# A change to a kernel

A Trainium2 kernel in raw Bass. Each change is traced through the code before it is run; then its result is given, and at the end why.

## The inputs

From the reference program:

~~~python
kernel_name = 'mk_macaron_d1_jaxref_r8_ea59f0'
~~~

The reference program's inputs, by name, type and shape:

~~~text
L0_attn_hidden_states: float32 [8, 256, 256]
L0_attn_in_proj_w: float32 [1408, 256]
L0_attn_conv_w: float32 [512, 1, 4]
L0_attn_conv_b: float32 [512]
L0_attn_dt_proj_w: float32 [512, 128]
L0_attn_dt_proj_b: float32 [512]
L0_attn_A_log: float32 [512, 16]
L0_attn_D_param: float32 [512]
L0_attn_out_proj_w: float32 [256, 512]
L0_attn_ln1_w: float32 [256]
L0_attn_ln2_w: float32 [256]
L0_attn_gate_w: float32 [1024, 256]
L0_attn_up_w: float32 [1024, 256]
L0_attn_down_w: float32 [256, 1024]
L0_ffn_gate_w: float32 [256, 32]
L0_ffn_wg: float32 [32, 256, 96]
L0_ffn_wu: float32 [32, 256, 96]
L0_ffn_wd: float32 [32, 96, 256]
L0_ffn_sg: float32 [256, 192]
L0_ffn_su: float32 [256, 192]
L0_ffn_sd: float32 [192, 256]
~~~

## The kernel

This version passes the check below. Parts that the changes do not touch are left out, as marked.

~~~python
import concourse.bass as bass
from concourse import mybir
from contextlib import ExitStack
P = 128
SEQ, BATCH, DM = 256, 8, 256
KC = DM // P
EXPERTS, FEXP, TOPK, FSH = 32, 96, 6, 192
DI, NST, DXB, RANK, TAPS = 512, 16, 128, 128, 4
JC = DI // P
INTER = 1024
EPS = 1e-5
# ... lines 12 to 17 stand in the diff
PAIRS = NST // 2
# ... lines 19 to 29 stand in the diff
    "store": {"x2_free": 16},
    "store_own": {"x2_free": 16},
    **{f"mg{i}": {"load_paced": 1, f"mlp_gu{i}": 16} for i in range(MSLOTS)},
    **{f"md{i}": {"load_paced": 1, f"mlp_down{i}": 16} for i in range(MSLOTS)},
# ... lines 34 to 53 left out
    "down": {"down_done": 1},
    "end": {"residual": KC},
    "r0": {"r_base": 1},
    "carry": {"carried": 1},
    "n1c": {"side_filled": 1},
# ... lines 59 to 64 stand in the diff
    **{f"rq{i}": {"routing": links} for i, links in enumerate(ROUTE)},
    "rt2": {"side_filled": 1, "comb_ready": 1},
    "z": {"side_filled": 1, "z_tanh": 1},
    "zm": {"z_done": 1},
    "x": {"side_filled": 1},
# ... lines 70 to 80 left out
    "sp_x": {"dtx": 1},
    "y0": {"y_init": 2},
    "ub": {"b_filled": 1, "decay": 2, "driven": 1},
    **{name: {"c_filled": 1, "scanned": 1, "read_out": 1, "y_sum": sums}
       for name, sums in (("unit_first", 0), ("unit", 1), ("unit_last", 3))},
# ... lines 86 to 104 stand in the diff
        return f"{item[0][:2]}{item[1] % MSLOTS}"
    if item[0] == "u" and item[2] == FFN_CHUNKS - 1:
        return "u_last"
    if item[0] == "sl":
        return f"sl_{item[1] // 2}"
    if item[0] == "unit":
        return {0: "unit_first", PAIRS - 1: "unit_last"}.get(item[1] % PAIRS, "unit")
    return item[0]
def ring_at(unit):
    return (unit[2] * UNITS + unit[1]) % 3
def sums_of(u):
    return {0: 0, PAIRS - 1: 3}.get(u % PAIRS, 1)
# ... lines 117 to 122 stand in the diff
    out = []
    for u in range(begin, end):
        j, p = u // PAIRS, u % PAIRS
        out += [("ub", u, item), ("unit", u, item)]
        out += [("yz", j - 1)] if p == 2 and j else []
    return out
def front(half, when):
    if half:
        return [("b_rest",), ("x", 1, when), ("xc", 1, when), ("xd", 1, when), ("dt", 1, when), ("xt", 1, when),
                ("sp", 1, when), ("xm", 1, when), ("split", 2, when), ("sr", 2, when), ("sp_dt", 1, when),
                ("sl", 2, when), ("z", 1, when), ("zm", 1, when), ("sp_x", 1, when), ("y0", 1, when)]
    return [("split", 0, when), ("sr", 0, when), ("x", 0, when), ("xc", 0, when), ("xd", 0, when), ("sl", 0, when),
            ("dt", 0, when), ("xt", 0, when), ("sp", 0, when), ("xm", 0, when), ("split", 1, when), ("sr", 1, when),
            ("sp_dt", 0, when), ("sl", 1, when), ("z", 0, when), ("zm", 0, when), ("sp_x", 0, when),
            ("y0", 0, when)]
def after(items, new, *befores):
    at = max(items.index(b) for b in befores) + 1
# ... lines 140 to 145 left out
        if it in done:
# ... lines 147 to 158 left out
        if fills and it[0] in ENDS:
            open_for[(ENDS[it[0]],) + it[1:]] = 0
    for it in items:
# ... lines 162 to 165 left out
OWN_SLOT = {BATCH - 1: "f1", BATCH: "f2", BATCH + 1: "f1"}
# ... lines 167 to 170 left out
def place(t, slot):
    if slot == "f2":
        return slice(SEQ, 2 * SEQ), slice(0, SEQ)
    half = half_of(t)
# ... lines 175 to 177 left out
def items_of(t):
# ... lines 179 to 182 left out
    own = OWN_SLOT.get(t)
    next_front = 1 <= t < BATCH
# ... lines 185 to 192 left out
    ln2 = norm("ln2") + routing("f2") if mlp and not own else []
# ... lines 194 to 199 left out
    if t == 0:
        early = [it for call in ("f1", "f2") for it in routing(call, ("early",)) + [("rt2", call)]]
        at = ff.index(("cmb", "ff", 0))
        return near(fetches + hand + merge(ff[:at], early, WEIGHT) +
                    merge(ff[at:-TAIL], ln1, WEIGHT) + ahead + ff[-TAIL:])
    chain = []
    if own:
        chain = (norm("ln2a") + routing("f1") if own == "f1" else norm("ln2") + routing("f2")) + [
            ("rt2", own), ("hx", own)]
# ... lines 209 to 222 stand in the diff
    if not mlp:
        out = fetches + hand + merge(ff[:-TAIL], light, weight) + ahead + ff[-TAIL:]
    elif own:
# ... lines 226 to 231 left out
    if next_front:
        at = out.index
        assert at(("fetch",)) < at(("n1", "lnA")) and at(("ub", UNITS // 2, t - 1)) < at(("split", 0, "next"))
        assert at(("yz", 1)) < min(at(("xc", 0, "next")), at(("z", 0, "next")))
    if ln2:
        assert out.index(("end", "mlp")) < out.index(("n1", "ln2"))
# ... lines 238 to 281 stand in the diff
    def starts(items):
        at, out = 0.0, []
        for it in items:
            out.append(at)
            at += length.get(it, length.get(it[0], 0.1))
        return [x / at for x in out]
    both = [(x, 0, i, it) for i, (x, it) in enumerate(zip(starts(heavy), heavy))]
    both += [(x, 1, i, it) for i, (x, it) in enumerate(zip(starts(light), light))]
    return [b[3] for b in sorted(both, key=lambda b: b[:3])]
# ... lines 291 to 304 left out
def ffn_items(t):
# ... lines 306 to 309 left out
    for p in range(FFN_CHUNKS + DLAG):
        now, before = p < FFN_CHUNKS, 1 <= p <= FFN_CHUNKS
# ... lines 312 to 316 left out
        out += [("down", "ff", p - DLAG)] if p >= DLAG else []
        out += [("by_g", "ff", p), ("u", "ff", p)] if now else []
        if late and p == 2:
# ... lines 320 to 327 stand in the diff
            out += [("wln", p % WSLOTS)]
    if t < BATCH - 1:
        out += [("end", "f1" if t == 0 else "f1n")]
# ... lines 331 to 336 left out
    if t in OWN_SLOT:
        out += [("end", "f2a")]
# ... lines 339 to 349 stand in the diff
    for it in items:
        light = it[0] in LAG
        if held is not None and (light or left == 0):
            out.append(held)
            held = None
        if light and LAG[it[0]]:
            held, left = it, LAG[it[0]]
        else:
            out.append(it)
# ... lines 359 to 365 stand in the diff
             "dt": [("dt_pre", 4)], "ub": [("scanned", 1)],
             **{name: [("read_out", 1)] for name in ("unit_first", "unit", "unit_last")},
             "outp": [("mixed", 2)]},
# ... lines 369 to 373 left out
class Ledger:
    def __init__(self, steps, turns, loop_at):
        self.steps, self.loop_at = steps, loop_at
        self.before, self.base = [], []
        self.uses = {pool: [] for pool in USES}
        total = dict(STARTS)
        for n, items in enumerate(steps):
            self.base.append(dict(total))
            local, at, mine = {}, {it: {} for it in items}, {pool: [] for pool in USES}
# ... lines 383 to 402 left out
def macaron_kernel(nc, d):
# ... lines 404 to 411 left out
    with ctx:
        def sb(name, shape, dt=F32):
            return ctx.enter_context(nc.sbuf_tensor(name, shape, dt))
# ... lines 415 to 420 stand in the diff
        PROJ = 2 * DI + DI + DXB + RANK
        w_in = sb("w_in", [P, KC, PROJ])
        w_dt = sb("w_dt", [P, DI])
        w_out = sb("w_out", [P, JC, DM])
        vecs = sb("vecs", [P, JC, 3 + TAPS])
        lnw = sb("lnw", [P, 2, KC])
# ... lines 427 to 432 stand in the diff
        sel_b = sb("sel_b", [PARTS * 32, NST * P], BF16)
        sel_c = sb("sel_c", [PARTS * 32, 4 * P], BF16)
# ... lines 435 to 437 left out
        hn = sb("hn", [P, KC, SEQ])
        hn_next = sb("hn_next", [P, KC, SEQ])
# ... lines 440 to 442 left out
        xc = {"f1": sb("xc_f1", [P, KC, SEQ]),
              "f2": sb("xc_f2", [P, KC, SEQ])}
# ... lines 445 to 458 stand in the diff
        dts = sb("dts", [P, JC, SEQ])
        dtx = sb("dtx", [P, JC, SEQ])
        y = xs
        rn = sb("rn", [P, KC, SEQ])
# ... lines 463 to 475 left out
        rows = nc.dram_tensor("rows", [3, P, PARTS, 2, SEQ], BF16, kind="Internal").ap()
# ... lines 477 to 487 left out
        side = [bank(f"side{i}") for i in range(SIDES)]
        names = sorted({s for g in GROWS.values() for s in g})
        sem = {s: ctx.enter_context(nc.semaphore(s)) for s in names}
# ... lines 491 to 497 left out
        zeroed = ctx.enter_context(nc.semaphore("zeroed"))
        SLICES = [(0, 2), (2, 8), (8, 16), (16, FFN_CHUNKS)]
        block = ctx.enter_context(nc.Block())
        class Step:
# ... lines 502 to 511 left out
            def count(self, s, item, k, back=0):
                return self.value(s, led.base[self.n].get(s, 0) + self.at[item].get(s, 0) + k - back)
            def prior(self, s):
                v = led.base[self.n].get(s, 0)
                return self.value(s, v) if v else None
# ... lines 517 to 519 left out
            def side_of(self, item, w=0):
                return side[self.use("side", item, w) % SIDES]
# ... lines 522 to 536 left out
        def walk(eng, do, late=False):
            for n, items in enumerate(steps):
                items = late_order(items) if late else items
# ... lines 540 to 553 left out
        def _(sp):
# ... lines 555 to 558 left out
            def do(s, it):
                if it[0] == "load":
                    if it[1]:
                        sp.wait_ge(sem["centered"], s.count("centered", ("nc", "ln1"), 1))
                    elif (least := s.prior("centered")) is not None:
                        sp.wait_ge(sem["centered"], least)
                    sp.dma_start(xin[:], d["x"][NORMED_IN[s.t()][it[1]]]).then_inc(sem["x_loaded"], 16)
                    if s.n == 0 and it[1] == 0:
                        for name, t in (("w_router", w_router), ("vecs", vecs), ("lnw", lnw),
                                        ("a_log", a_neg)):
                            sp.dma_start(t[:], d[name]).then_inc(w_small, 16)
                        for name, t in (("ident", ident), ("sel_e", sel_e), ("sel_b", sel_b),
# ... lines 571 to 580 stand in the diff
                    if c == FFN_CHUNKS - 4:
                        for name, t in (("w_in", w_in), ("w_dt", w_dt), ("w_out", w_out)):
                            sp.dma_start(t[:], d[name]).then_inc(w_mamba, 16)
                if it[0] == "keep_w":
# ... lines 585 to 590 stand in the diff
                    before = c - WSLOTS if it[0] == "wl" else last_in(i)
                    if before == FFN_CHUNKS - 1:
# ... lines 593 to 595 left out
                    if s.n <= 2:
                        sp.wait_ge(sem[f"w_kept{i}"], 16 * (last_in(i) // WSLOTS + 1))
                    sp.dma_start(wr[i][:].bitcast(F32), w_halves[c]).then_inc(sem[f"w_back{i}"], 16)
                if it[0] == "sl":
# ... lines 600 to 604 left out
                    for a in range(PARTS):
                        src = rows[i].rearrange("(q r) a h s -> a r q h s", q=4)[a]
                        to = slice(32 * a, 32 * a + 32)
                        if i == 0:
                            dst, src = bst[to, 0:2, :], src[:, 0:2, 0, :]
                        else:
                            dst = cst[to, :, 2 * (i - 1):2 * i, :]
                        sp.dma_start(dst, src).then_inc(sem[f"stacked_{i // 2}"], 16)
                if it[0] == "b_rest":
                    if (least := s.prior("b_filled")) is not None:
                        sp.wait_ge(sem["b_filled"], least)
                    for a in range(PARTS):
                        src = rows[0].rearrange("(q r) a h s -> a r q h s", q=4)[a]
# ... lines 618 to 623 left out
                if it[0] == "fetch":
                    sp.wait_ge(sem["r_base"], s.count("r_base", ("r0",), 1))
                    stored = "b_stored" if s.t() in (1, 3, 5) else "a_stored"
# ... lines 627 to 651 left out
        def _(pe):
            mm = nc.tensor.matmul
            pe.wait_ge(w_mean, 16)
            first_mamba = [True]
            def glu_half(s, it, half):
# ... lines 657 to 660 left out
                for k in range(KC):
                    mm(out, w[:, 0, half, k, :], x_hi[:, k, a:b], start=(k == 0), stop=False)
                    mm(out, w[:, 0, half, k, :], x_lo[:, k, a:b], start=False, stop=False)
                    last = mm(out, w[:, 1, half, k, :], x_hi[:, k, a:b], start=False,
                              stop=(k == KC - 1))
                return last
            def do(s, it):
                kind = it[0]
                if kind == "g":
# ... lines 670 to 675 left out
                    if ("ws", c) in s.at:
                        pe.wait_ge(sem["w_split"], s.count("w_split", ("ws", c), 1))
                    elif c < WSLOTS:
                        pe.wait_ge(sem[back], s.prior(back))
# ... lines 680 to 684 left out
                elif kind == "u" and it[2] < FFN_CHUNKS - 1:
                    for over, least in s.last_use("gub", it):
                        pe.wait_ge(sem[over], least)
                    glu_half(s, it, 1).then_inc(sem["u_filled"], 1)
# ... lines 689 to 695 stand in the diff
                    else:
                        pe.wait_ge(sem[landed], s.count(landed, ("mg", c), 16))
                    for over, least in s.last_use("gub", it):
                        pe.wait_ge(sem[over], least)
# ... lines 700 to 707 stand in the diff
                    a, b = spans[s.n]
                    if c == 0:
                        for call in ("f1", "f2"):
                            if ("rt2", call) in s.at:
# ... lines 712 to 716 left out
                elif kind == "down":
# ... lines 718 to 740 left out
                    for k in range(KC):
                        w = wm_down[c % MSLOTS][:, k, :] if mlp else w_down[0:r, c, k * P:(k + 1) * P]
                        last = mm(acc[k][:, a:b], w, h[0:r, a:b], start=(c == 0),
                                  stop=(c == (MLP_CHUNKS if mlp else FFN_CHUNKS) - 1))
                    last.then_inc(sem["down_done"], 1)
                elif kind_of(it) == "n1c":
                    src = {"ln1": xin, "ln1b": xin, "lnA": x1, "lnO": x1, "ln2": x2, "ln2a": x2}[it[1]]
# ... lines 748 to 758 left out
                    for k in range(KC):
                        last = mm(s.side_of(it)[:, 0:SEQ], mean_w[:], src[:, k, :],
                                  start=(k == 0), stop=(k == KC - 1))
                    last.then_inc(sem["side_filled"], 1)
# ... lines 763 to 769 left out
                    last.then_inc(sem["side_filled"], 1)
# ... lines 771 to 773 left out
                    pe.wait_ge(sem["normed"], s.count("normed", it, 0))
# ... lines 775 to 782 left out
                    last.then_inc(sem["side_filled"], 1)
# ... lines 784 to 794 left out
                    last.then_inc(sem["side_filled"], 1)
                elif kind in ("z", "x", "split"):
                    if kind == "split" and it[1] == 0:
                        rms = "rms1" if it[2] == "next" else "rmsO"
                        pe.wait_ge(sem["normed"], s.count("normed", ("nm", rms), KC))
# ... lines 800 to 805 left out
                    at = {"z": 2 * it[1] * P, "x": DI + 2 * it[1] * P,
                          "split": 2 * DI + 2 * it[1] * P}[kind]
                    for h in range(2):
                        for k in range(KC):
                            last = mm(b[:, h * SEQ:(h + 1) * SEQ],
                                      w_in[:, k, at + h * P:at + (h + 1) * P], rn[:, k, :],
                                      start=(k == 0), stop=(k == KC - 1))
                    last.then_inc(sem["side_filled"], 1)
                elif kind == "dt":
# ... lines 815 to 818 left out
                    for h in range(2):
                        j = 2 * it[1] + h
                        last = mm(b[:, h * SEQ:(h + 1) * SEQ], w_dt[:, j * P:(j + 1) * P], dtr[:],
                                  start=True, stop=True)
                    last.then_inc(sem["side_filled"], 1)
                elif kind in ("ub", "unit"):
# ... lines 825 to 832 left out
                    for h in range(2):
                        n = 2 * p + h
                        if kind == "ub":
                            last = mm(b[:, h * SEQ:(h + 1) * SEQ], sel_b[:, n * P:(n + 1) * P],
                                      bst[:, j, :], start=True, stop=True)
                        else:
                            last = mm(b[:, h * SEQ:(h + 1) * SEQ], sel_c[:, (n % 4) * P:(n % 4 + 1) * P],
                                      cst[:, n // 4, j, :], start=True, stop=True)
                    last.then_inc(sem["b_filled" if kind == "ub" else "c_filled"], 1)
                elif kind == "outp":
                    pe.wait_ge(sem["y_gated"], s.count("y_gated", ("yz", JC - 1), 1))
# ... lines 844 to 846 left out
                    for k in range(KC):
                        for j in range(JC):
                            last = mm(b[:, k * SEQ:(k + 1) * SEQ], w_out[:, j, k * P:(k + 1) * P],
                                      yg[:, j, :], start=(j == 0), stop=(j == JC - 1))
                    last.then_inc(sem["side_filled"], 1)
            walk(pe, do)
        @block.scalar
        def _(act):
            A = nc.scalar.activation
            act.wait_ge(w_small, 16 * 4)
            A(a_neg[:], a_neg[:], ACT.Exp).then_inc(a_exp, 1)
            act.wait_ge(zeroed, 3)
            def do(s, it):
# ... lines 860 to 871 stand in the diff
                    act.wait_ge(sem["comb_filled"], s.count("comb_filled", it, 1))
                    if c >= CSLOTS:
# ... lines 874 to 877 left out
                    A(weight[c % CSLOTS][:, a:b], s.gub_of(it)[:, a:b], ACT.Copy).then_inc(
                        sem["comb_copied"], 1)
                elif kind == "u":
# ... lines 881 to 886 left out
                    if c >= USLOTS:
                        act.wait_ge(sem["hidden"], s.count("hidden", ("by_u", "ff", c - USLOTS), 1))
                    elif (least := s.prior("hidden")) is not None:
                        act.wait_ge(sem["hidden"], least)
                    if c == FFN_CHUNKS - 1:
                        A(u_sb[c % USLOTS][0:REST, a:b], s.gub_of(("g", "ff", c))[P - REST:P, a:b],
                          ACT.Copy).then_inc(sem["u_copied"], 1)
                    else:
                        A(u_sb[c % USLOTS][:, a:b], s.gub_of(it)[:, a:b], ACT.Copy).then_inc(sem["u_copied"], 1)
                elif kind in ("g", "gum"):
# ... lines 897 to 904 left out
                    A(hid[c % HSLOTS][0:r, a:b], s.gub_of(it)[0:r, a:b], ACT.Tanh,
                      scale=0.5).then_inc(sem["tanh_done"], 1)
                elif kind == "nc" or kind_of(it) == "n1r":
                    src = next((xc[call] for call in xc if it[1] in NORMS_OF[call]),
# ... lines 909 to 917 stand in the diff
                elif kind == "n2":
# ... lines 919 to 925 stand in the diff
                    for j in range(2 * it[1], 2 * it[1] + 2):
                        A(y[:, j, :], xs[:, j, :], ACT.Copy, scale=vecs[:, j, 0:1]).then_inc(sem["y_init"], 1)
# ... lines 928 to 933 stand in the diff
                      ACT.Exp, scale=-1.0).then_inc(sem["rt_exp"], 1)
                elif kind == "z":
                    act.wait_ge(sem["side_filled"], s.count("side_filled", it, 1))
                    j = 2 * it[1]
                    if (least := s.count("y_gated", it, 0)) is not None:
                        act.wait_ge(sem["y_gated"], least)
                    A(z2[:, j:j + 2, :], pair(s.side_of(it)), ACT.Tanh,
                      scale=0.5).then_inc(sem["z_tanh"], 1)
                elif kind == "xt":
                    act.wait_ge(sem["conv"], s.count("conv", ("xd",) + it[1:], TAPS))
# ... lines 944 to 947 left out
                    A(tmp[:], xs[:, 2 * it[1]:2 * it[1] + 2, :], ACT.Tanh).then_inc(sem["x_tanh"], 1)
                elif kind == "split":
                    act.wait_ge(sem["side_filled"], s.count("side_filled", it, 1))
# ... lines 951 to 953 left out
                    if it[1] == 0:
                        A(dtr[:], b[:, 1, :], ACT.Copy).then_inc(sem["part_hi"], 1)
                        A(parts[:, 0, 0, :], b[:, 0, :], ACT.Copy).then_inc(sem["part_hi"], 1)
# ... lines 957 to 963 left out
                elif kind == "dt":
                    act.wait_ge(sem["side_filled"], s.count("side_filled", it, 1))
# ... lines 966 to 969 left out
                    for h in range(2):
                        j = 2 * it[1] + h
                        A(ubuf[:, h, :], b[:, h, :], ACT.Abs, bias=vecs[:, j, 1:2]).then_inc(sem["dt_pre"], 1)
                        A(dts[:, j, :], b[:, h, :], ACT.Relu, bias=vecs[:, j, 1:2]).then_inc(sem["dt_pre"], 1)
                    act.wait_ge(sem["dt_pre"], s.count("dt_pre", it, 4))
                    A(ubuf[:], ubuf[:], ACT.Exp, scale=-1.0).then_inc(sem["dt_exp"], 1)
                elif kind == "sp":
# ... lines 977 to 979 left out
                    A(lbuf[:], ubuf[:], ACT.Ln, bias=1.0).then_inc(sem["dt_ln"], 1)
                elif kind == "ub":
# ... lines 982 to 989 left out
                    for h in range(2):
                        n = 2 * p + h
                        A(decay[u % 2][:, h, 1:SEQ], dts[:, j, 1:SEQ], ACT.Exp,
                          scale=a_neg[:, j, n:n + 1]).then_inc(sem["decay"], 1)
            walk(act, do)
        @block.vector
# ... lines 996 to 1006 stand in the diff
            v.tensor_scalar(vecs[:, :, 2:], vecs[:, :, 2:], 0.5, None, ALU.mult).then_inc(a_ready, 1)
            dve.wait_ge(a_ready, 3)
            def do(s, it):
# ... lines 1010 to 1016 left out
                elif kind == "by_g":
# ... lines 1018 to 1022 left out
                    dve.wait_ge(sem["tanh_done"], s.count("tanh_done", of, 1))
                    if c == FFN_CHUNKS - 1:
                        dve.wait_ge(sem["u_copied"], s.count("u_copied", ("u", "ff", c), 1))
# ... lines 1026 to 1034 stand in the diff
                    last = ("down", "mlp", MLP_CHUNKS - 1) if call == "mlp" else ("down", "ff", FFN_CHUNKS - 1)
                    dve.wait_ge(sem["down_done"], s.count("down_done", last, 1))
                    src, dst, scale = {"f1": (x1, x1, 0.25), "mlp": (res, x2, 0.5),
# ... lines 1038 to 1042 left out
                    if call == "mlp" and times[s.n] >= BATCH:
                        dve.wait_ge(sem["x2_free"], s.prior("x2_free"))
                    if call == "mlp" and ("keep",) in s.at:
                        dve.wait_ge(sem["kept"], s.count("kept", ("keep",), 1))
# ... lines 1047 to 1054 left out
                elif kind == "hx":
                    cols, tokens = place(s.t(), it[1])
                    src = xc[it[1]][:, :, tokens]
                    dve.wait_ge(sem["normed"], s.count("normed", it, 0))
                    v.tensor_copy(x_hi[:, :, cols], src).then_inc(sem["x_hi"], 1)
                    dve.wait_ge(sem["x_hi"], s.count("x_hi", it, 1))
                    v.tensor_tensor(x_lo[:, :, cols], src, x_hi[:, :, cols].bitcast(F32),
                                    ALU.subtract).then_inc(sem["x_split"], 1)
                elif kind == "keep":
                    stored = "b_stored" if s.t() == 3 else "x2_free"
                    dve.wait_ge(sem[stored], s.prior(stored))
                    v.tensor_copy(x2kept[:], x2[:]).then_inc(sem["kept"], 1)
                elif kind == "r0":
                    dve.wait_ge(sem["normed"], s.count("normed", it, 0))
                    if ("end", "mlp") in s.at:
                        dve.wait_ge(sem["residual"], s.count("residual", ("end", "mlp"), KC))
                    v.tensor_tensor(res[:], x1[:], hn_next[:], ALU.add).then_inc(sem["r_base"], 1)
                elif kind == "nc":
                    src, dst = {"ln1": (xin, xc["f1"]), "ln1b": (xin, xc["f2"]), "lnA": (x1, hn_next), "lnO": (x1, hn_next),
# ... lines 1074 to 1078 left out
                    elif (least := s.count("x_split", it, 0)) is not None:
                        dve.wait_ge(sem["x_split"], least)
                    mean = ("n1", it[1])
                    dve.wait_ge(sem["side_filled"], s.count("side_filled", mean, 1))
# ... lines 1083 to 1097 stand in the diff
                    dve.wait_ge(sem["side_filled"], s.count("side_filled", it, 1))
                    cols = place(s.t(), it[1])[0]
                    if (least := s.prior("comb_filled")) is not None:
# ... lines 1101 to 1109 left out
                elif kind in ("xc", "xd"):
                    of = ("x",) + it[1:]
                    dve.wait_ge(sem["side_filled"], s.count("side_filled", of, 1))
                    if kind == "xd":
                        dve.wait_ge(sem["conv"], s.count("conv", ("xc",) + it[1:], TAPS))
                    taps = range(TAPS - 1, TAPS // 2 - 1, -1) if kind == "xc" else range(TAPS // 2 - 1, -1, -1)
                    done = 0
                    if (least := s.count("y_gated", it, 0)) is not None:
                        dve.wait_ge(sem["y_gated"], least)
# ... lines 1119 to 1189 left out
                        dve.wait_ge(sem["y_sum"], least)
# ... lines 1191 to 1199 left out
                    dve.wait_ge(sem["y_sum"], s.count("y_sum", ("unit", PAIRS * j + PAIRS - 1, s.t() - 1), 3))
                    dve.wait_ge(sem["z_done"], s.count("z_done", it, 0))
                    v.tensor_tensor(yg[:, j], y[:, j], z2[:, j], ALU.mult).then_inc(sem["y_gated"], 1)
                elif kind == "om":
                    dve.wait_ge(sem["side_filled"], s.count("side_filled", ("outp",), 1))
# ... lines 1205 to 1207 left out
                    v.scalar_tensor_tensor(hn[:], b, 0.5, hn[:], ALU.mult, ALU.add).then_inc(sem["mixed"], 1)
                    v.scalar_tensor_tensor(res[:], b, 0.5, res[:], ALU.mult, ALU.add).then_inc(sem["mixed"], 1)
# ... lines 1210 to 1257 left out
        def _(pool):
            def do(s, it):
                if it[0] in ("mg", "md", "mgn", "mdn"):
                    c, gu = it[1], it[0][1] == "g"
                    signal, user = ("m_filled", "gum") if gu else ("down_done", "down")
                    if it[0][-1] != "n":
                        pool.wait_ge(sem[signal], s.count(signal, (user, "mlp", c - MSLOTS), 1))
                    elif ("end", "mlp") in s.at:
                        pool.wait_ge(sem[signal], s.count(signal, (user, "mlp", MLP_CHUNKS - 1), 1))
                    if (least := s.count("load_paced", it, 0)) is not None:
                        pool.wait_ge(sem["load_paced"], least)
# ... lines 1269 to 1275 stand in the diff
                            sem[f"mlp_down{c % MSLOTS}"], 16)
                if it[0] == "by_u":
                    c = it[2]
# ... lines 1279 to 1283 left out
                    nc.gpsimd.tensor_tensor(h, h, u_sb[c % USLOTS][0:r, a:b], ALU.mult).then_inc(sem["hidden"], 1)
                if it[0] == "by_comb":
# ... lines 1286 to 1289 left out
                    pool.wait_ge(sem["comb_copied"], s.count("comb_copied", ("cmb", "ff", c // 3), 1))
# ... lines 1291 to 1299 left out
                            pool.wait_ge(sem["y_sum"], least)
                        add(ysum, ring[:, ring_at(("unit", u - 1, it[2]))], ring[:, ring_at(it)], ALU.add).then_inc(sem["y_sum"], 1)
                    else:
                        pool.wait_ge(sem["y_sum"], s.count("y_sum", it, 0))
                        add(ysum, ysum, ring[:, ring_at(it)], ALU.add).then_inc(sem["y_sum"], 1)
                    if p == PAIRS - 1:
                        pool.wait_ge(sem["y_sum"], s.count("y_sum", it, 1))
                        add(ysum[:, 0], ysum[:, 0], ysum[:, 1], ALU.add).then_inc(sem["y_sum"], 1)
                        pool.wait_ge(sem["y_init"], s.count("y_init", it, 0))
                        pool.wait_ge(sem["y_sum"], s.count("y_sum", it, 2))
                        add(y[:, j], y[:, j], ysum[:, 0], ALU.add).then_inc(sem["y_sum"], 1)
            walk(pool, do, late=True)
def kernel(**inputs):
# ... lines 1313 to 1322 left out
    xt = c(x.reshape(BATCH, SEQ, KC, P).transpose(0, 3, 2, 1))
# ... lines 1324 to 1330 left out
    w_gu = np.stack([columns(g["ffn_wg"], g["ffn_sg"]), columns(g["ffn_wu"], g["ffn_su"])], axis=2)
    w_gu[-1, :, 0, :, REST:], w_gu[-1, :, 1] = w_gu[-1, :, 1, :, 0:REST], 0.0
    down = feat(np.concatenate([by_quarter(g["ffn_wd"]), g["ffn_sd"],
# ... lines 1334 to 1336 left out
    w_mlp = np.concatenate([hidden_chunks(g["attn_gate_w"]), hidden_chunks(g["attn_up_w"]),
                            g["attn_down_w"].T.reshape(MLP_CHUNKS, P, KC, P)], axis=2)
# ... lines 1339 to 1352 left out
    lnw = np.stack([g["attn_ln1_w"], g["attn_ln2_w"]])
# ... lines 1354 to 1378 left out
~~~

## The check

Each version is built for the chip and then run in the instruction-level simulator with its race detector on. The run must end, and the outputs must be finite and agree with the reference within bounds. A version can fail by a data race, a semaphore race, a deadlock, NaN or inf, wrong values, a read of memory that it has not written, or a refusal by the build. The simulator fills memory that was never written with NaN and refuses most reads of bytes that still belong to an earlier tile. The race detector takes semaphore waits and drains, with what follows from them, as order. Queue order serves between TensorE's matmuls and transposes, except in the row-tile case below; on another engine it does not order a compute instruction's write after an earlier compute instruction's read, whatever the distance. It also counts as data races, when nothing orders them, two engines on one PSUM bank and 32-partition quadrant, reads included; two matmuls from different row tiles of one tiling mode into one bank and quadrant; and two Pool instructions in which different Q7 cores both read or both write the same 16 partitions, the cores being counted from each operand's start partition. A wait on an engine's compute instruction covers its earlier compute instructions. Most reads of SBUF or PSUM bytes last written under another tensor's name are refused, padding included.

## Change 1, to the kernel above

~~~diff
--- before.py
+++ after.py
@@ -12,6 +12,7 @@
 ROUTED = EXPERTS * FEXP // P
 FFN_CHUNKS = ROUTED + -(-FSH // P)
 MLP_CHUNKS = INTER // P
+RAW_ORDER = [c for n in range(FFN_CHUNKS) for c in [n] + ([FFN_CHUNKS + n // 3] if n % 3 == 2 and n // 3 < MLP_CHUNKS else [])]
 REST = FSH % P
 PARTS = 3
 TT = SEQ // P
@@ -19,11 +20,12 @@
 LEAD = 6
 UNITS = JC * PAIRS
 SCW = EXPERTS + 2
-WSLOTS, MSLOTS, HSLOTS, USLOTS = 6, 3, 5, 3
+WSLOTS, MSLOTS, HSLOTS, USLOTS = 4, 3, 5, 3
 SIDES, GUBS = 3, 3
 TRIPLES, CSLOTS = ROUTED // 3, 3
 RAWS, WAHEAD = 3, 3
 ROUTE = (2, 3, 1, 3, 2, 2, 2, 4)
+RMS_OF = {"lnA": "rms1", "lnO": "rmsO"}
 NORMS_OF = {"f1": ("ln1", "ln2a"), "f2": ("ln2", "ln1b")}
 GROWS = {
     "load": {"x_loaded": 16},
@@ -59,6 +61,7 @@
     "nc": {"centered": 1, "squared": 1},
     "n1r": {"squared": 1},
     "n2": {"side_filled": 1, "logged": 1, "rstd": 1},
+    "n2s": {"side_filled": 1, "logged": 2, "rstd": 2},
     "nmc": {"normed": 1},
     "nmr": {"normed": KC},
     "rt1": {"side_filled": 1, "rt_exp": 1},
@@ -86,19 +89,27 @@
     "yz": {"y_gated": 1},
     "outp": {"side_filled": 1},
     "om": {"mixed": 2},
+    "hm": {"m_hi": 1, "m_split": 1},
+    **{f"keep_m{i}": {f"m_kept{i}": 16} for i in range(MSLOTS)},
 }
 STARTS = {}
+def raw_at(c):
+    return RAW_ORDER.index(c)
 def kind_of(item):
     if item[0] == "n1":
         return "n1r" if item[1][:3] == "rms" else "n1c"
+    if item[0] == "n2" and item[1] in RMS_OF:
+        return "n2s"
     if item[0] == "nm":
         return "nmr" if item[1][:3] == "rms" else "nmc"
     if item[0] == "rq":
         return f"rq{item[2]}"
     if item[0] in ("wl", "wln"):
         return f"wl{item[1] % WSLOTS}"
+    if item[0] == "keep_m":
+        return f"keep_m{item[1] % MSLOTS}"
     if item[0] == "raw":
-        return f"raw{item[1] % RAWS}"
+        return f"raw{raw_at(item[1]) % RAWS}"
     if item[0] == "keep_w":
         return f"keep_w{item[1] % WSLOTS}"
     if item[0] in ("mg", "md", "mgn", "mdn"):
@@ -117,6 +128,8 @@
 def norm(which):
     centred = [] if which[:3] == "rms" else [("nc", which)]
     return [("n1", which)] + centred + [("n2", which), ("nm", which)]
+def norms(which):
+    return [("n1", which), ("nc", which), ("n2", which), ("nm", RMS_OF[which]), ("nm", which)]
 def routing(call, when=()):
     return [("rt1", call) + when] + [("rq", call, i) + when for i in range(len(ROUTE))]
 def unit_items(item, begin, end):
@@ -209,14 +222,14 @@
         chain = mlp_items() + ahead + chain
         if not mamba:
             return chain + ff
-    follow = norm("lnA") + norm("rms1") + merge(front(0, "next"), ln2, SPACES.get(t, SPACE)) if next_front else ln2
-    light = norm("lnO") + norm("rmsO") + front(0, "own") if t == 1 else []
+    follow = norms("lnA") + merge(front(0, "next"), ln2, SPACES.get(t, SPACE)) if next_front else ln2
+    light = norms("lnO") + front(0, "own") if t == 1 else []
     space = SPACES.get(t, SPACE)
     begun = merge(unit_items(t - 1, 0 if t == 1 else lead(t), UNITS // 2), front(1, "own") + ln1, space)
     light += begun
     units = unit_items(t - 1, UNITS // 2, UNITS)
     light += merge(units, follow, space) if follow else units
-    last = [("yz", JC - 1), ("outp",), ("om",)] + norm("rms2")
+    last = [("yz", JC - 1), ("outp",), ("om",)] + norm("rms2") + [("hm",)]
     light += merge(unit_items(t, 0, lead(t + 1)), last, space) if next_front else last
     weight = WEIGHTS.get(t, WEIGHT if next_front else ENDING)
     turns = [("end", "mlp")] if mlp else [("nm", "lnO")]
@@ -238,44 +251,17 @@
     return out
 WEIGHT = {"n1": 0.5, "nc": 0.7, "n2": 0.5, "nm": 1, "rq": 0.75, "split": 0.5, "sr": 0.9, "sl": 0.9, "x": 0.5, "xc": 1.6, "xd": 1.6,
           "xm": 0.7, "z": 0.5, "zm": 0.7, "dt": 0.5, "sp": 1.6, "sp_dt": 1.6, "sp_x": 0.9, "y0": 0.6,
-          "ub": 2, "unit": 2, "rt1": 1, "yz": 0.4, "outp": 0.5, "om": 1.6,
+          "ub": 2, "unit": 2, "rt1": 1, "yz": 0.4, "outp": 0.5, "om": 1.6, "hm": 0.7,
           "g": 1.3, "u": 1.3, "down": 1.7, "gum": 1.7, "cmb": 0.2,
           **{(k, w): x for w in ("lnO", "rmsO") for k, x in (("n1", 2), ("nc", 2), ("n2", 3), ("nm", 2))},
           **{(k, i, "own"): x for k, i, x in (("split", 0, 2), ("x", 0, 2), ("sr", 0, 2), ("dt", 0, 2), ("xt", 0, 2),
                                               ("split", 1, 2), ("sr", 1, 2), ("z", 0, 2), ("sp", 0, 2))}}
 SPACE = {"n1": 1.4, "nc": 5, "n2": 3, "nm": 4, ("n1", "rms1"): 4, ("nm", "rms1"): 5, "rq": 0.75, "split": 1.4, "sr": 2, "sl": 2, "x": 1.4, "xc": 2, "xd": 2, "xt": 2,
          "xm": 2, "z": 1.4, "zm": 2, "dt": 2, "sp": 2, "sp_dt": 2, "sp_x": 1, "y0": 1, "ub": 2, "unit": 2, "rt1": 2,
-         "yz": 0.1, "outp": 4, "om": 2, ("yz", JC - 1): 2, ("n1", "rms2"): 2}
+         "yz": 0.1, "outp": 4, "om": 2, "hm": 0.5, ("yz", JC - 1): 2, ("n1", "rms2"): 2}
 ENDING = {**WEIGHT, ("unit", UNITS - 1, BATCH - 1): 8, ("yz", JC - 1): 3, "outp": 3, ("n1", "rms2"): 3,
           ("n2", "rms2"): 3, ("nm", "rms2"): 2}
-WEIGHTS = {
-    0: {**WEIGHT, },
-    1: {**WEIGHT, "xm": 1.35, "unit": 3.62, "rt1": 1.28, "u": 0.82, ("n2", "rmsO"): 1.75,
-        ("split", 0, "own"): 2.16, ("sp", 0, "own"): 2.74},
-    2: {**WEIGHT, "zm": 0.39, "ub": 4.28, "cmb": 0.25},
-    3: {**WEIGHT, "nm": 0.65, "split": 0.37, "sr": 1.08, "xm": 0.46, "zm": 0.42, "dt": 0.42, "sp": 0.81,
-        "y0": 0.5, "ub": 1.43, "rt1": 0.28, "outp": 0.17, "u": 1.22, "down": 3.23, "cmb": 0.49,
-        ("n1", "rmsO"): 7.55, ("nc", "rmsO"): 2.81, ("n2", "rmsO"): 2.95, ("nm", "rmsO"): 0.92,
-        ("split", 0, "own"): 2.14, ("sr", 0, "own"): 0.84, ("dt", 0, "own"): 1.59,
-        ("xt", 0, "own"): 2.5, ("sr", 1, "own"): 1.17, ("z", 0, "own"): 12.23},
-    7: {**WEIGHT, "nc": 0.39, "sl": 1.2, "z": 0.62, "sp_x": 1.1, "down": 1.68, "cmb": 0.38,
-        ("split", 0, "own"): 1.87, ("sp", 0, "own"): 2.05},
-    8: {**ENDING, "y0": 0.91, "yz": 0.31, ("n1", "lnO"): 0.95, ("n2", "lnO"): 2.79, ("nc", "rmsO"): 0.91,
-        ("sr", 0, "own"): 1.09, ("unit", UNITS - 1, 7): 19.23},
-}
-SPACES = {
-    1: {**SPACE, "nm": 4.97, ("n1", "rms1"): 7.37, "sr": 3.91, "sl": 3.15, "xd": 6.16, "sp_dt": 2.34,
-        "y0": 1.71, "ub": 2.34, "unit": 2.56, "outp": 4.47, "om": 1.4, ("yz", JC - 1): 2.32,
-        ("n1", "rms2"): 2.2},
-    2: {**SPACE, ("n1", "rms1"): 2.05, ("nm", "rms1"): 5.67, "xc": 2.41, "xt": 7.7, "z": 1.11, "zm": 1.69,
-        "sp_dt": 2.25, "ub": 1.32, "om": 0.49, ("yz", JC - 1): 4.87},
-    3: {**SPACE, "n1": 1.06, "nc": 6.18, "n2": 3.83, ("n1", "rms1"): 7.17, "sl": 1.9, "xt": 1.01, "xm": 1.31,
-        "ub": 3.07, "unit": 1.96, "rt1": 1.38, "outp": 1.97},
-    7: {**SPACE, "nc": 12.16, ("n1", "rms1"): 5.3, "z": 1.61, "dt": 1.85, "ub": 1.46},
-    8: {**SPACE, "y0": 1.98, "ub": 1.76, ("n1", "rms2"): 3.78},
-}
-for t in (4, 5, 6):
-    WEIGHTS[t], SPACES[t] = WEIGHTS[3], SPACES[3]
+WEIGHTS, SPACES = {}, {}
 TAIL = 6
 DLAG = 4
 def merge(heavy, light, length):
@@ -320,8 +306,9 @@
             out += [("cmb", "ff", 0), ("by_comb", "ff", 0), ("by_comb", "ff", 1)]
         if splits:
             out += [("keep_w", p)] if now else []
-            out += [("raw", p + RAWS)] if p + RAWS < FFN_CHUNKS else []
-            out += [("ws", p + WAHEAD)] if p + WAHEAD < FFN_CHUNKS else []
+            for c in RAW_ORDER[raw_at(p + RAWS - 1) + 1:raw_at(p + RAWS) + 1] if p + RAWS < FFN_CHUNKS else []:
+                out += [("raw", c), ("ws", c)]
+            out += [("keep_m", p // 3)] if p % 3 == 2 and p // 3 < MLP_CHUNKS else []
         elif p + WSLOTS < FFN_CHUNKS:
             out += [("wl", p + WSLOTS)]
         if now and more and p == last_in(p % WSLOTS):
@@ -339,11 +326,11 @@
     return out + ([("store_own",)] if t >= BATCH else [])
 LAG = {"n1": 0, "nc": 0, "n2": 0, "nm": 3, "rq": 0, "split": 0, "sr": 0, "sl": 0, "x": 0, "xc": 0, "xd": 0, "xt": 0,
        "xm": 0, "z": 0, "zm": 0, "dt": 0, "sp": 1, "sp_dt": 0, "sp_x": 0, "y0": 0, "ub": 0, "unit": 1, "rt1": 0, "outp": 0, "om": 0,
-       "r0": 0, "yz": 0}
+       "r0": 0, "yz": 0, "hm": 0}
 LATE = {"centered", "normed", "gated", "hidden", "m_hidden", "weighted", "residual", "x_hi", "x_split", "kept",
         "r_base", "routing", "comb_ready", "z_done", "conv", "x_done", "part_rest",
         "part_lo", "dt_fix", "dtx", "driven", "scanned", "read_out",
-        "y_gated", "mixed", "y_sum", "w_split", "load_paced"} | {
+        "y_gated", "mixed", "m_split", "y_sum", "w_split", "load_paced"} | {
             f"mlp_{w}{i}" for w in ("gu", "down") for i in range(MSLOTS)}
 def late_order(items):
     out, held, left = [], None, 0
@@ -359,7 +346,7 @@
             left -= 1
     return out + ([held] if held is not None else [])
 USES = {
-    "side": {"n1c": [("centered", 1)], "n2": [("logged", 1)],
+    "side": {"n1c": [("centered", 1)], "n2": [("logged", 1)], "n2s": [("logged", 2)],
              "rt1": [("rt_exp", 1)], "rt2": [("comb_ready", 1)],
              "z": [("z_done", 1)], "x": [("conv", TAPS)],
              "split": [("part_rest", 1)],
@@ -415,6 +402,7 @@
         def bank(name):
             return ctx.enter_context(nc.psum_tensor(name, [P, 512], F32))
         w_halves = nc.dram_tensor("w_halves", [FFN_CHUNKS, P, 2, 2, KC, P], F32, kind="Internal").ap()
+        mlp_halves = nc.dram_tensor("mlp_halves", [MLP_CHUNKS, P, 2, 2, KC, P], F32, kind="Internal").ap()
         w_raw = [sb(f"w_raw{i}", [P, 2, KC, P]) for i in range(RAWS)]
         w_down = sb("w_down", [P, FFN_CHUNKS, DM])
         w_router = sb("w_router", [P, KC, EXPERTS])
@@ -427,6 +415,7 @@
         a_neg = sb("a_neg", [P, JC, NST])
         mean_w = sb("mean_w", [P, P])
         eps_col = sb("eps_col", [P, 1])
+        eps_sq = sb("eps_sq", [P, 1])
         marks = sb("marks", [P, TT, 2])
         ident = sb("ident", [P, P], BF16)
         sel_e = sb("sel_e", [PARTS * EXPERTS, TRIPLES * P], BF16)
@@ -445,14 +434,17 @@
         x_hi = sb("x_hi", [P, KC, 2 * SEQ], F32R)
         x_lo = sb("x_lo", [P, KC, 2 * SEQ], F32R)
         xn_mlp = sb("xn_mlp", [P, KC, SEQ])
+        xn_hi = sb("xn_hi", [P, KC, SEQ], F32R)
+        xn_lo = sb("xn_lo", [P, KC, SEQ], F32R)
         comb = sb("comb", [PARTS * EXPERTS, 2 * SEQ], BF16)
         u_sb = [sb(f"u_sb{i}", [P, 2 * SEQ]) for i in range(USLOTS)]
         weight = [sb(f"weight{i}", [P, 2 * SEQ]) for i in range(CSLOTS)]
         wr = [sb(f"wr{i}", [P, 2, 2, KC, P], F32R) for i in range(WSLOTS)]
-        wm_gu = [sb(f"wm_gu{i}", [P, 2 * KC, P]) for i in range(MSLOTS)]
+        wm_gu = [sb(f"wm_gu{i}", [P, 2, 2, KC, P], F32R) for i in range(MSLOTS)]
         wm_down = [sb(f"wm_down{i}", [P, KC, P]) for i in range(MSLOTS)]
         sq = sb("sq", [P, KC, SEQ])
         rstd = sb("rstd", [P, SEQ])
+        rstd_rms = sq[:, 0, :]
         hid = [sb(f"hid{i}", [P, 2 * SEQ]) for i in range(HSLOTS)]
         z2 = sb("z2", [P, JC, SEQ])
         xs = sb("xs", [P, JC, SEQ])
@@ -571,10 +563,14 @@
                                         ("sel_c", sel_c)):
                             sp.dma_start(t[:], d[name]).then_inc(consts, 16)
                 if it[0] == "raw":
-                    c = it[1]
-                    if c >= RAWS:
-                        sp.wait_ge(sem["w_split"], s.count("w_split", ("ws", c - RAWS), 1))
-                    sp.dma_start(w_raw[c % RAWS][:], d["w_gu"][c]).then_inc(sem[f"w_raw{c % RAWS}"], 16)
+                    c, at = it[1], raw_at(it[1])
+                    if at >= RAWS:
+                        sp.wait_ge(sem["w_split"], s.count("w_split", ("ws", RAW_ORDER[at - RAWS]), 1))
+                    if c < FFN_CHUNKS:
+                        sp.dma_start(w_raw[at % RAWS][:], d["w_gu"][c]).then_inc(sem[f"w_raw{at % RAWS}"], 16)
+                    else:
+                        sp.dma_start(w_raw[at % RAWS][:].rearrange("p h k f -> p (h k) f"),
+                                     d["w_mlp"][c - FFN_CHUNKS, :, 0:2 * KC]).then_inc(sem[f"w_raw{at % RAWS}"], 16)
                     for i, (lo, hi) in enumerate(SLICES):
                         if c == max(lo, RAWS - 1):
                             ffn_slice(i)
@@ -585,6 +581,10 @@
                     c = it[1]
                     sp.wait_ge(sem["w_split"], s.count("w_split", ("ws", c), 1))
                     sp.dma_start(w_halves[c], wr[c % WSLOTS][:].bitcast(F32)).then_inc(sem[f"w_kept{c % WSLOTS}"], 16)
+                if it[0] == "keep_m":
+                    c = it[1]
+                    sp.wait_ge(sem["w_split"], s.count("w_split", ("ws", FFN_CHUNKS + c), 1))
+                    sp.dma_start(mlp_halves[c], wm_gu[c % MSLOTS][:].bitcast(F32)).then_inc(sem[f"m_kept{c % MSLOTS}"], 16)
                 if it[0] in ("wl", "wln"):
                     c = it[1]
                     i = c % WSLOTS
@@ -689,7 +689,7 @@
                 elif kind == "gum":
                     c = it[2]
                     if c == 0:
-                        pe.wait_ge(sem["normed"], s.prior("normed"))
+                        pe.wait_ge(sem["m_split"], s.prior("m_split"))
                     landed = f"mlp_gu{c % MSLOTS}"
                     if c < MSLOTS:
                         pe.wait_ge(sem[landed], s.prior(landed))
@@ -700,8 +700,10 @@
                     b, w = s.gub_of(it), wm_gu[c % MSLOTS]
                     for half in range(2):
                         for k in range(KC):
-                            last = mm(b[:, half * SEQ:(half + 1) * SEQ], w[:, half * KC + k, :],
-                                      xn_mlp[:, k, :], start=(k == 0), stop=(k == KC - 1))
+                            out = b[:, half * SEQ:(half + 1) * SEQ]
+                            mm(out, w[:, 0, half, k, :], xn_hi[:, k, :], start=(k == 0), stop=False)
+                            mm(out, w[:, 0, half, k, :], xn_lo[:, k, :], start=False, stop=False)
+                            last = mm(out, w[:, 1, half, k, :], xn_hi[:, k, :], start=False, stop=(k == KC - 1))
                     last.then_inc(sem["m_filled"], 1)
                 elif kind == "cmb":
                     c = it[2]
@@ -860,12 +862,19 @@
                 kind = it[0]
                 if kind == "ws":
                     c = it[1]
-                    raw, kept = f"w_raw{c % RAWS}", f"w_kept{c % WSLOTS}"
+                    raw, kept = f"w_raw{raw_at(c) % RAWS}", f"w_kept{c % WSLOTS}"
                     act.wait_ge(sem[raw], s.count(raw, ("raw", c), 16))
+                    if c >= FFN_CHUNKS:
+                        m = c - FFN_CHUNKS
+                        if m >= MSLOTS:
+                            stored = f"m_kept{m % MSLOTS}"
+                            act.wait_ge(sem[stored], s.count(stored, ("keep_m", m - MSLOTS), 16))
+                        A(wm_gu[m % MSLOTS][:, 0], w_raw[raw_at(c) % RAWS][:], ACT.Copy).then_inc(sem["w_hi"], 1)
+                        return
                     if c >= WSLOTS:
                         act.wait_ge(sem["u_filled"], s.count("u_filled", ("u", "ff", c - WSLOTS), 1))
                         act.wait_ge(sem[kept], s.count(kept, ("keep_w", c - WSLOTS), 16))
-                    A(wr[c % WSLOTS][:, 0], w_raw[c % RAWS][:], ACT.Copy).then_inc(sem["w_hi"], 1)
+                    A(wr[c % WSLOTS][:, 0], w_raw[raw_at(c) % RAWS][:], ACT.Copy).then_inc(sem["w_hi"], 1)
                 elif kind == "cmb":
                     c = it[2]
                     a, b = spans[s.n]
@@ -909,9 +918,6 @@
                                hn if it[1] == "rms2" else hn_next)
                     if kind == "nc":
                         act.wait_ge(sem["centered"], s.count("centered", it, 1))
-                    elif it[1] != "rms2":
-                        ln = "lnA" if it[1] == "rms1" else "lnO"
-                        act.wait_ge(sem["normed"], s.count("normed", ("nm", ln), 1))
                     else:
                         act.wait_ge(sem["mixed"], s.count("mixed", ("om",), 1))
                     A(sq[:], src[:], ACT.Square).then_inc(sem["squared"], 1)
@@ -919,7 +925,13 @@
                     act.wait_ge(sem["side_filled"], s.count("side_filled", it, 1))
                     A(rstd[:], s.side_of(it)[:, 0:SEQ], ACT.Ln,
                       bias=eps_col[:, 0:1]).then_inc(sem["logged"], 1)
-                    act.wait_ge(sem["logged"], s.count("logged", it, 1))
+                    joint = it[1] in RMS_OF
+                    if joint:
+                        A(rstd_rms, s.side_of(it)[:, 0:SEQ], ACT.Ln, bias=eps_sq[:, 0:1],
+                          scale=1.0 + EPS).then_inc(sem["logged"], 1)
+                    act.wait_ge(sem["logged"], s.count("logged", it, 2 if joint else 1))
+                    if joint:
+                        A(rstd_rms, rstd_rms, ACT.Exp, scale=-0.5).then_inc(sem["rstd"], 1)
                     A(rstd[:], rstd[:], ACT.Exp, scale=-0.5).then_inc(sem["rstd"], 1)
                 elif kind == "y0":
                     act.wait_ge(sem["dtx"], s.count("dtx", ("sp_x",) + it[1:], 1))
@@ -928,6 +940,9 @@
                 elif kind == "carry":
                     act.wait_ge(sem["normed"], s.count("normed", it, 0))
                     A(hn[:], hn_next[:], ACT.Copy).then_inc(sem["carried"], 1)
+                elif kind == "hm":
+                    act.wait_ge(sem["normed"], s.count("normed", ("nm", "rms2"), KC))
+                    A(xn_hi[:], xn_mlp[:], ACT.Copy).then_inc(sem["m_hi"], 1)
                 elif kind == "rt1":
                     act.wait_ge(sem["side_filled"], s.count("side_filled", it, 1))
                     A(e_sc[:], s.side_of(it)[:, 0:TT * EXPERTS].rearrange("p (a e) -> p a e", a=TT),
@@ -996,11 +1011,12 @@
         def _(dve):
             v = nc.vector
             v.memset(eps_col[:], EPS).then_inc(zeroed, 1)
+            v.memset(eps_sq[:], EPS * EPS).then_inc(zeroed, 1)
             v.memset(marks[:, :, 0:1], -1.0).then_inc(zeroed, 1)
             v.memset(marks[:, :, 1:2], -2.0).then_inc(zeroed, 1)
             for i in range(2):
                 v.memset(decay[i][:, :, 0:1], 0.0).then_inc(zeroed, 1)
-            dve.wait_ge(zeroed, 5)
+            dve.wait_ge(zeroed, 6)
             dve.wait_ge(a_exp, 1)
             v.tensor_scalar(a_neg[:], a_neg[:], -1.0, None, ALU.mult).then_inc(a_ready, 1)
             v.tensor_copy(sc[:, :, EXPERTS:SCW], marks[:]).then_inc(a_ready, 1)
@@ -1026,9 +1042,10 @@
                     v.scalar_tensor_tensor(h, h, 1.0, s.gub_of(of)[0:r, a:b], ALU.add,
                                            ALU.mult).then_inc(sem["gated"], 1)
                 elif kind == "ws":
-                    w = wr[it[1] % WSLOTS]
+                    c = it[1]
+                    w = wr[c % WSLOTS] if c < FFN_CHUNKS else wm_gu[(c - FFN_CHUNKS) % MSLOTS]
                     dve.wait_ge(sem["w_hi"], s.count("w_hi", it, 1))
-                    v.tensor_tensor(w[:, 1], w_raw[it[1] % RAWS][:], w[:, 0].bitcast(F32),
+                    v.tensor_tensor(w[:, 1], w_raw[raw_at(c) % RAWS][:], w[:, 0].bitcast(F32),
                                     ALU.subtract).then_inc(sem["w_split"], 1)
                 elif kind == "end":
                     call = it[1]
@@ -1083,15 +1100,24 @@
                     v.tensor_tensor(dst[:], src[:], twice(s.side_of(mean)[:, 0:SEQ]),
                                     ALU.subtract).then_inc(sem["centered"], 1)
                 elif kind == "nm":
-                    dve.wait_ge(sem["rstd"], s.count("rstd", ("n2", it[1]), 1))
+                    ln = next((a for a, b in RMS_OF.items() if it[1] in (a, b)), None)
+                    if ln is None:
+                        dve.wait_ge(sem["rstd"], s.count("rstd", ("n2", it[1]), 1))
+                    else:
+                        dve.wait_ge(sem["rstd"], s.count("rstd", ("n2", ln), 1 if kind_of(it) == "nmr" else 2))
+                        if kind_of(it) == "nmc":
+                            dve.wait_ge(sem["normed"], s.count("normed", ("nm", RMS_OF[ln]), KC))
                     if kind_of(it) == "nmr":
-                        src, dst, i = (hn, xn_mlp, 1) if it[1] == "rms2" else (hn_next, rn, 0)
+                        src, dst, i, by = (hn, xn_mlp, 1, rstd) if ln is None else (hn_next, rn, 0, rstd_rms)
                         for k in range(KC):
-                            v.scalar_tensor_tensor(dst[:, k, :], src[:, k, :], lnw[:, i, k:k + 1], rstd[:],
+                            v.scalar_tensor_tensor(dst[:, k, :], src[:, k, :], lnw[:, i, k:k + 1], by[:, :],
                                                    ALU.mult, ALU.mult).then_inc(sem["normed"], 1)
                     else:
                         dst = next((xc[call] for call in xc if it[1] in NORMS_OF[call]), hn_next)
                         v.tensor_tensor(dst[:], dst[:], twice(rstd[:, :]), ALU.mult).then_inc(sem["normed"], 1)
+                elif kind == "hm":
+                    dve.wait_ge(sem["m_hi"], s.count("m_hi", it, 1))
+                    v.tensor_tensor(xn_lo[:], xn_mlp[:], xn_hi[:].bitcast(F32), ALU.subtract).then_inc(sem["m_split"], 1)
                 elif kind == "rq":
                     route(s, it)
                 elif kind == "rt2":
@@ -1269,7 +1295,9 @@
                     nc.gpsimd.tensor_tensor(pool_pace[:], eps_col[:], eps_col[:],
                                             ALU.add).then_inc(sem["load_paced"], 1)
                     if gu:
-                        pool.dma_start(wm_gu[c % MSLOTS][:], d["w_mlp"][c, :, 0:2 * KC]).then_inc(
+                        if s.n == 2:
+                            pool.wait_ge(sem[f"m_kept{c % MSLOTS}"], s.prior(f"m_kept{c % MSLOTS}"))
+                        pool.dma_start(wm_gu[c % MSLOTS][:].bitcast(F32), mlp_halves[c]).then_inc(
                             sem[f"mlp_gu{c % MSLOTS}"], 16)
                     else:
                         pool.dma_start(wm_down[c % MSLOTS][:], d["w_mlp"][c, :, 2 * KC:3 * KC]).then_inc(
~~~

### Trace

1. Hunks in order.
   - `RAW_ORDER`, `raw_at`: MLP chunks (numbers 26 to 33) join the raw queue; `w_raw` slots go by position.
   - `WSLOTS` 6→4: `wr`, `w_kept*`, `w_back*`.
   - `RMS_OF`, `n2s`, `norms`: `logged` 2, `rstd` 2, side-bank release at `logged` 2.
   - `hm`: `m_hi`, `m_split`, new `xn_hi`, `xn_lo`. `keep_m`: `m_kept0..2`, DRAM `mlp_halves`.
   - Schedule: `WEIGHTS, SPACES = {}, {}`, `hm` in `LAG`, `m_split` in `LATE`.
   - Buffers: `eps_sq`, `wm_gu` now `[P,2,2,KC,P]` F32R, `rstd_rms = sq[:,0,:]`.
   - SP `raw` and `keep_m`; PE `gum` with three matmuls per k; ACT `ws`, `n2`, `hm`; DVE `zeroed` 6, `ws`, `nm`, `hm`; Pool `mg`/`mgn` from `mlp_halves`.

2. Raw order by hand. `FFN_CHUNKS` = 24+2 = 26, so `RAW_ORDER` = 0,1,2,26,3,4,5,27,... At p=0 the slice is `[raw_at(2)+1 : raw_at(3)+1]` = [3:5], giving 26 and 3. p=1 gives 4, p=3 gives 27 and 6, p=21 gives 33 and 24, p=22 gives 25. Every chunk appears once, provided the unprinted prologue queues 0 to 2 as before. Raw 26 has position 3, slot 0, and waits for `ws` of `RAW_ORDER[0]` = 0. `w_split` is DVE's; DVE waited `w_hi`, so ACT's read of the slot is covered too.

3. Can a new wait close a cycle? MLP chunk m is split at p=3m and kept at p=3m+2; p=26 gives 8, excluded. For m=3 (p=9) ACT waits `keep_m` 0, issued at p=2; for m=7 (p=21) `keep_m` 4, issued at p=14. For FFN chunk c=p+3, ACT waits `u` and `keep_w` of c-4 = p-1, both listed earlier. SP's `raw` waits only for splits three positions earlier. No cycle in the printed order.

4. `WSLOTS` 4: `last_in` gives 22 to 25, and `16 * (last_in(i) // WSLOTS + 1)` follows the constant: slot 0 keeps chunks 0,4,...,24, seven transfers, 24//4+1 = 7. The special last chunk 25 is in slot 1 and is caught by `before == FFN_CHUNKS - 1`. These counts agree.

5. Split bytes. `w_mlp[c, :, 0:2*KC]` is gate KC then up KC, matching `p h k f -> p (h k) f`. ACT writes `wm_gu[..][:,0]`, DVE writes `[:,1]` after `w_hi`, `keep_m` stores after `w_split`. The reload has the same shape and bitcast, so both halves hold written bytes. SBUF sizes per partition: `wr` −8192, `wm_gu` +6144, `xn_hi`/`xn_lo` +4096, `eps_sq` +4: about +2 KiB. The total cannot be formed from the printed declarations.

6. Pool reload against `keep_m`. Slots 0,1,2 are last stored by `keep_m` 6,7,5; ACT never waits those. The explicit guard on Pool is `if s.n == 2: pool.wait_ge(sem[f"m_kept..."], s.prior(...))`. Is n=2 the first reloading step? `gum` for `c < MSLOTS` waits `s.prior(landed)`, so the first loads sit a step before the first MLP. The list of steps is omitted. Since t=0 routes `f1` and `f2` early in its own FFN, their norms `ln1` and `ln1b` must come before it; `load` with `s.n == 0`, and the guard `s.n <= 2` on `w_kept`, both suit a preliminary step, making t=0 n=1 and t=1 n=2. Then the prefetch at t=1 has n=2, and the prior totals are 48, 48, 32, all stores. If n equalled t, the prefetch at n=1 would be without this wait. The printed evidence favours the guarded reading, but does not settle it. Later steps follow Pool's own waited step.

7. Joint norm arithmetic. LN then RMS gives c/sqrt(v+eps) / sqrt(v/(v+eps)+eps) = c/sqrt(v(1+eps)+eps²). The code's Ln has `scale=1.0 + EPS` and bias `eps_sq` = EPS², then Exp of −0.5. `nmr` multiplies the still-centred `hn_next`, before `nmc` scales it in place. The values agree.

8. Order inside it. Both Ln read the side bank after `side_filled`; release is `logged` 2. The second Ln overwrites `sq[:,0]`, whose PE reader is that same `side_filled` matmul. Both Exp wait `logged` 2. `rstd` 1 is the rms column, 2 the LN one; `nmr` waits 1, `nmc` waits 2 plus `normed` KC, covering the overwrite of `hn_next` after reading.

9. Does the next Square overwrite `sq` while DVE still reads `rstd_rms`? The Square waits `centered` or `mixed`, a later DVE item. `late_order` holds `nm` but flushes it before any light item, so both `nm` precede the next `nc` or `om`. The removed `normed` wait in `n1r` belonged only to rms1/rmsO, which no longer have that item. `rn` before its rewrite is covered by the chain `rstd` → `side_filled`, PE's `n2` after the former front's matmuls.

10. `hm`. ACT reads `xn_mlp` after `normed` KC; DVE subtracts after `m_hi`; PE waits `m_split` prior, transitively after both. The rewrite of `xn_hi` follows `nm rms2`, whose `rstd` wait lies behind PE work after the former `gum`, as the rewrite of `xn_mlp` already required. In late order, `hm` (lag 0) flushes the held `nm` first.

11. `gum`: F32R on both sides, one start and one stop per half; half 0 finishes before half 1 starts, so the cleared `has_written` bits do no harm, as the Trainium skill's PSUM page explains. Both halves of 256 columns fit one bank.

12. `zeroed`: ACT waits 3 = `eps_col`, `eps_sq`, first mark, all DVE in order, so `eps_sq` is written before the Ln. DVE's wait of 6 equals 1+1+2+2.

13. Empty `WEIGHTS`/`SPACES` fall to the defaults through `.get`. The merge order moves, while each list's internal order stays; ledger counts are rebuilt from it. The assertions on `yz`, `ub` and `end` cannot be computed without the omitted lists.

14. Forecast: the riskiest access is Pool's overwrite of `wm_gu` during the last `keep_m` stores, closed by the `s.n == 2` wait if t=1 is step 2, as the `s.n <= 2` guard suggests. Remaining doubts are that index, SBUF total and the default merge order. A pass is the likelier result.

Verdict before the run: it passes the check (chance of passing: 69 in 100).

### Result

The version passed the check.

## Why change 1 passed

A near version failed with a data race:

~~~text
RaceCondition: Single-core race (core 0)
WRITE(hn_next) without proper synchronization with prior op READ(hn_next) which is DVE instruction #173, but this WRITE is only synchronized with DVE instructions through #170.
Prior Instruction I-13373 : DVE TensorScalarPtr wait:S[rstd]>=5 out=[dt.float32@rn_set:[[512, 128], [1, 256]]] in=[dt.float32@hn_next_set:[[512, 128], [1, 256]], dt.float32@lnw_set:[[4, 128], [1, 1]], dt.float32@sq_set:[[512, 128], [1, 256]]] op0=AluOpType.mult reverse0=False op1=AluOpType.mult reverse1=False apply_transpose=False is_tensor_scalar_addr=False is_scalar_tensor_tensor=True is_tensor_tensor_scan=False negate_second_output=False  update:S[normed]++1
[cut]
~~~

From that version to this one:

~~~diff
--- before.py
+++ after.py
@@ -1106,4 +1106,6 @@
                     else:
                         dve.wait_ge(sem["rstd"], s.count("rstd", ("n2", ln), 1 if kind_of(it) == "nmr" else 2))
+                        if kind_of(it) == "nmc":
+                            dve.wait_ge(sem["normed"], s.count("normed", ("nm", RMS_OF[ln]), KC))
                     if kind_of(it) == "nmr":
                         src, dst, i, by = (hn, xn_mlp, 1, rstd) if ln is None else (hn_next, rn, 0, rstd_rms)
~~~

The fused norm makes `("nm", "lnA")` or `("nm", "lnO")` scale `hn_next` in place after its `nmr` partner has read it. In `nmr`, KC = 2 `scalar_tensor_tensor` instructions read `hn_next` with `rstd_rms`, each raising `normed` by 1. Then `nmc` runs `v.tensor_tensor(dst[:], dst[:], ...)` with `dst` equal to `hn_next`. Both are on DVE, and the check's rule is that queue order there does not order a write after an earlier read.

The near version made `nmc` wait only on `rstd`, which ACT raises and which says nothing of DVE's recent reads. The message names a DVE TensorScalarPtr, `wait:S[rstd]>=5`, reading `hn_next` and `sq` and writing `rn`: that is `nmr`. It calls the WRITE synchronized only through #170, short of #173. The writer is cut off, but is likely `nmc`, since the only differing lines sit there: `if kind_of(it) == "nmc"` with a `normed` wait for `("nm", RMS_OF[ln])` at `KC`. A full KC covers both reads. The earlier chain wrote `hn_next` first and read the result, so it had no such pair.

The second risky place, Pool overwriting `wm_gu` during the last `keep_m` stores, has the `s.n == 2` wait on `m_kept`. The simulator accepted it; the chip was not run.

The trace in hindsight. The forecast was right. Step 8 decided it: it names "`normed` KC, covering the overwrite of `hn_next` after reading", exactly the near version's missing line. The last step instead ranked the `wm_gu` reload as riskiest. 

Step 6 guessed the step index from `s.n <= 2`. Steps 9 and 10 assumed that DVE walks in late order, which is not printed, though the plain order keeps the same sequence. Step 2 leaned on an unprinted prologue, and step 13 left the asserts open. The pass settles that the kernel fits, that the default merge order builds, and that no race was detected on the reload.

To carry over. When two chained operations are fused so that one instruction reads a buffer the next one overwrites on the same VectorE queue, check for a wait or drain that covers the reader, such as a wait on the reader's own semaphore at its full count, not only for one on the semaphore of the other operand's producer.
